# A change to a kernel

A Trainium2 kernel in Tile. Each change is traced through the code before it is run; then its result is given, and at the end why.

## The inputs

The reference program's inputs, by name, type and shape:

~~~text
x: float32 [8, 16, 256, 256]
L0_conv_weights: float32 [3, 3, 16, 8, 16]
L1_conv_base_weight: float32 [16, 16, 9, 9]
L1_conv_spline_weight: float32 [16, 16, 9, 9, 8]
L1_conv_spline_scaler: float32 [16, 16, 9, 9]
L1_conv_bias_weight: float32 [16]
L2_conv_Wq: float32 [256, 256]
L2_conv_bq: float32 [256]
L2_conv_Wk: float32 [256, 256]
L2_conv_bk: float32 [256]
L2_conv_Wv: float32 [256, 256]
L2_conv_bv: float32 [256]
L3_conv_weight: float32 [16, 16, 3, 3]
~~~

## The kernel

This version passes the check below. Parts that the changes do not touch are left out, as marked.

~~~python
from contextlib import ExitStack
import numpy as np
import concourse.bass as bass
import concourse.tile as tile
from concourse import mybir
from concourse._compat import with_exitstack
F32 = mybir.dt.float32
AF = mybir.ActivationFunctionType
ALU = mybir.AluOpType
AX = mybir.AxisListType
PSUM = bass.MemoryType.PSUM
DRAM = bass.MemoryType.DRAM
B, C, H, W = 8, 16, 256, 256
P = 128
# ... lines 15 to 31 stand in the diff
        "group": (lo[:, None] // 2 == lo[None, :] // 2) / 16.0,
        "same_lo": lo[:, None] == lo[None, :],
        "ones": np.ones((P, P)),
        "mean": np.full((P, P), 1.0 / P),
# ... lines 36 to 44 stand in the diff
    at = 0
    cols = []
    for name, a in parts.items():
        a = np.asarray(a, np.float32)
        _CONST[name] = (at, a.shape[1])
        at += a.shape[1]
        cols.append(a)
    return np.ascontiguousarray(np.concatenate(cols, 1))
def _ident3():
    a = np.zeros((R3 + 2, C, 3, C, R3), np.float32)
    for c in range(C):
        for r in range(R3):
            a[r + 1, c, 1, c, r] = 1.0
    return a.reshape(P, 3 * C * R3)
def _embedding():
    n = 256
    pos = np.arange(C * n, dtype=np.float32)[:, None]
    step = np.float32(-(np.log(10000.0) / n))
    div = np.exp(np.arange(0, n, 2, dtype=np.float32) * step).astype(np.float32)
    ang = (pos * div).astype(np.float32)
    emb = np.zeros((C * n, n), np.float32)
    emb[:, 0::2] = np.sin(ang)
    emb[:, 1::2] = np.cos(ang)
    emb = emb.reshape(C, 2, P, 2, 8, 16)
# ... lines 69 to 81 stand in the diff
    main = np.zeros((8, C, 9, 3, 8, C), np.float32)
    edge = np.zeros((8, C, 9, 3, 2, 2, C), np.float32)
    for ro in range(8):
        for dh in range(3):
            ri = ro + dh - 1
            if 0 <= ri < 8:
                main[ri, :, :, :, ro] = bt[:, :, dh]
    edge[7, :, :, :, 0, 0] = bt[:, :, 0]
    edge[0, :, :, :, 1, 1] = bt[:, :, 2]
    main = main.reshape(P, 9 * 3 * P)
    edge = edge.reshape(P, 9 * 3 * 64)
    b1 = np.tile(bias, 8).reshape(P, 1)
    qk = np.concatenate([wq.T, wk.T], 1).reshape(2, P, 512).transpose(1, 0, 2)
    v = wv.T.reshape(2, P, 256).transpose(1, 0, 2)
    bqk = np.broadcast_to(np.concatenate([bq, bk]), (P, 512))
    b2v = bv.reshape(2, P).T
    l3 = np.zeros((R3 + 2, C, 3, C, R3), np.float32)
    for dh in range(3):
        for dw in range(3):
            for ro in range(R3):
                l3[ro + dh, :, dw, :, ro] = w3[:, :, 2 - dh, 2 - dw].T
    l3 = l3.reshape(P, 3 * C * R3)
    made = dict(l0=l0, sw=sw, sc=sc, main=main, edge=edge, b1=b1, qk=qk, v=v, bqk=bqk, b2v=b2v, l3=l3)
    return {k: np.ascontiguousarray(a, np.float32) for k, a in made.items()}
class _Net:
    def __init__(self, ctx, tc, d, out):
        self.tc, self.nc, self.d, self.out = tc, tc.nc, d, out
        self.const = ctx.enter_context(tc.tile_pool(name="const", bufs=1))
        self.dram = ctx.enter_context(tc.tile_pool(name="scratch", bufs=1, space=DRAM))
        nc = self.nc
        nc.scalar.preload_act_table_set("natural_log_exp_and_others")
        n = d["consts"].shape[1]
# ... lines 114 to 119 stand in the diff
    def rstd(self, pool, var, name):
        nc = self.nc
        n = var.shape[1]
        v = pool.tile([P, n], F32, name=f"{name}_v")
        nc.vector.tensor_scalar(v, var, EPS, None, ALU.add)
        r = pool.tile([P, n], F32, name=f"{name}_r")
        nc.scalar.activation(r, v, AF.Ln)
        nc.scalar.activation(r, r, AF.Exp, scale=-0.5)
        t = pool.tile([P, n], F32, name=f"{name}_t")
        nc.vector.tensor_tensor(t, r, r, ALU.mult)
        nc.vector.tensor_tensor(t, t, v, ALU.mult)
        nc.vector.tensor_scalar(t, t, -0.5, 1.5, ALU.mult, ALU.add)
        nc.vector.tensor_tensor(r, r, t, ALU.mult)
        return r
    def combine(self, pool, psum, avg, mean, var, name):
        nc = self.nc
        n = mean.shape[1]
        ps = psum.tile([P, n], F32, name=f"{name}_pm", tag="gn")
        nc.tensor.matmul(ps, avg, mean, start=True, stop=True)
        m = pool.tile([P, n], F32, name=f"{name}_m")
        nc.vector.tensor_copy(m, ps)
        e = pool.tile([P, n], F32, name=f"{name}_e")
        nc.vector.tensor_tensor(e, mean, m, ALU.subtract)
        nc.vector.tensor_tensor(e, e, e, ALU.mult)
        nc.vector.tensor_tensor(e, e, var, ALU.add)
        ps2 = psum.tile([P, n], F32, name=f"{name}_pv", tag="gn")
        nc.tensor.matmul(ps2, avg, e, start=True, stop=True)
        return m, self.rstd(pool, ps2, name)
    def by_channel(self, pool, psum, m, r, name, sel="same_lo"):
        nc = self.nc
        dg = pool.tile([P, 2, 8], F32, name=f"{name}_dg_{sel}")
        nc.vector.tensor_scalar(dg[:, 0, :], self.k["hi8"], m, None, ALU.mult)
        nc.vector.tensor_scalar(dg[:, 1, :], self.k["hi8"], r, None, ALU.mult)
        ps = psum.tile([P, 2, 8], F32, name=f"{name}_pb_{sel}", tag="gn")
        nc.tensor.matmul(ps, self.k[sel], dg, start=True, stop=True)
        out = self.const.tile([P, 2, 8], F32, name=f"{name}_bc_{sel}")
        nc.vector.tensor_copy(out, ps)
        return out
    def stats_bc(self, st, name, sels=("same_lo",)):
        nc, tc = self.nc, self.tc
        with tc.tile_pool(name=f"{name}_sb", bufs=1) as pool, tc.tile_pool(
            name=f"{name}_ps", bufs=1, space=PSUM
        ) as psum:
            mv = pool.tile([P, 2], F32, name=f"{name}_mv")
            nc.vector.bn_aggr(mv, st.rearrange("p n s -> p (n s)"))
            m, r = self.combine(pool, psum, self.k["pair"], mv[:, 0:1], mv[:, 1:2], name)
            return [self.by_channel(pool, psum, m, r, name, sel) for sel in sels]
    def stats0(self):
        nc, tc = self.nc, self.tc
        x = self.d["x"].rearrange("b c h w -> (b c) (h w)")
        n, cols = 16, 4096
        with tc.tile_pool(name="s0", bufs=3) as pool, tc.tile_pool(name="s0s", bufs=1) as one:
            st = one.tile([P, n * 8, 6], F32, name="st0")
            for i in range(n):
                t = pool.tile([P, cols], F32, name="xs")
# ... lines 175 to 352 stand in the diff
            while todo or going:
                if todo and turn % APART == 0:
                    going.append(one_tile(todo.pop(0)))
                turn += 1
                going = [g for g in going if next(g, "end") != "end"]
            return stats
    def layer1(self, bc, bc8, images=range(B), strips=range(16)):
        nc, tc = self.nc, self.tc
        with ExitStack() as st:
            one = st.enter_context(tc.tile_pool(name="l1_one", bufs=1))
            tw = one.tile([P, 4, 3, 2, C], F32, name="tw")
            wm = one.tile([P, 3, 4, 2 * C], F32, name="wm")
            we = one.tile([P, 3, 2, 2 * C], F32, name="we")
            with tc.tile_pool(name="l1_w", bufs=1) as pool:
                sw = pool.tile([P, 9, 9 * C], F32, name="sw")
                nc.sync.dma_start(out=sw.rearrange("p m f -> p (m f)"), in_=self.d["sw"])
                sc = pool.tile([P, 9, 9 * C], F32, name="sc")
                nc.sync.dma_start(out=sc.rearrange("p m f -> p (m f)"), in_=self.d["sc"])
                main = pool.tile([P, 9, 3 * P], F32, name="main")
                nc.sync.dma_start(out=main.rearrange("p m f -> p (m f)"), in_=self.d["main"])
                edge = pool.tile([P, 9, 3 * 64], F32, name="edge")
                nc.sync.dma_start(out=edge.rearrange("p m f -> p (m f)"), in_=self.d["edge"])
                nc.vector.tensor_tensor(sw, sw, sc, ALU.mult)
                ws = pool.tile([P, 3, 3, C], F32, name="ws")
                wf = ws.rearrange("p h w o -> p (h w o)")
                nc.vector.tensor_reduce(wf, sw.rearrange("p m f -> p f m"), AX.X, ALU.add)
                nc.vector.tensor_scalar(wf, wf, 1.0 / 6.0, None, ALU.mult)
# ... lines 380 to 383 left out
                nc.vector.tensor_reduce(
                    wm.rearrange("p w q m -> p (w q m)"), main.rearrange("p m f -> p f m"), AX.X, ALU.add
                )
                nc.vector.tensor_reduce(
                    we.rearrange("p w q m -> p (w q m)"), edge.rearrange("p m f -> p f m"), AX.X, ALU.add
                )
            nc.scalar.preload_act_table_set("silu_and_others")
            io = st.enter_context(tc.tile_pool(name="l1_io", bufs=2))
            mid = st.enter_context(tc.tile_pool(name="l1_mid", bufs=2))
            psum = st.enter_context(tc.tile_pool(name="l1_ps", bufs=4, space=PSUM))
            b1 = one.tile([P, 1], F32, name="b1")
            nc.sync.dma_start(out=b1, in_=self.d["b1"])
            sd = one.tile([P, 8], F32, name="sd")
            nc.vector.tensor_scalar(sd, bc8[:, 1, :], 1.0 / GRID_H, None, ALU.mult)
            bd = one.tile([P, 8], F32, name="bd")
            nc.vector.tensor_tensor(bd, bc8[:, 0, :], sd, ALU.mult)
            bz = one.tile([P, 8], F32, name="bz")
            nc.vector.tensor_tensor(bz, bc[:, 0, :], bc[:, 1, :], ALU.mult)
            nc.vector.tensor_scalar(bz, bz, -1.0, None, ALU.mult)
            nc.vector.tensor_scalar(bd, bd, -1.0, self.k["centre"], ALU.mult, ALU.add)
            two = one.tile([P, 1], F32, name="two")
            nc.vector.memset(two, 2.0)
            def bases(pool, out, d):
                shape = list(d.shape)
                h = pool.tile(shape, F32, name="h")
                nc.scalar.activation(h, d, AF.Relu, bias=two, scale=-1.0)
                e = pool.tile(shape, F32, name="e")
                nc.vector.tensor_scalar(e, d, 1.0, 1.0, ALU.min, ALU.subtract)
                nc.scalar.activation(h, h, AF.Square)
                g = pool.tile(shape, F32, name="g")
                nc.scalar.activation(g, e, AF.Square, scale=2.0)
                nc.vector.scalar_tensor_tensor(h, d, 2.0, h, ALU.subtract, ALU.mult)
                nc.vector.tensor_tensor(g, g, e, ALU.mult)
                nc.vector.tensor_tensor(out, g, h, ALU.subtract)
            d0 = one.tile([P, 1], F32, name="d0")
            nc.scalar.activation(d0, self.k["centre"], AF.Abs)
            z0 = one.tile([P, 1], F32, name="z0")
            bases(one, z0, d0)
            zrow = one.tile([P, WP], F32, name="zrow")
            nc.vector.tensor_copy(zrow, z0.to_broadcast([P, WP]))
            ring = []
            for i in range(4):
                t = one.tile([P, 8, 2, WP], F32, name=f"bases{i}")
                for col in (0, WP - 1):
                    nc.vector.tensor_copy(
                        t[:, :, :, col : col + 1].rearrange("p r k o -> p (r k) o"),
                        z0.unsqueeze(1).to_broadcast([P, 16, 1]),
                    )
                ring.append(t)
            sring = []
            for i in range(4):
                s = one.tile([P, 2, WP], F32, name=f"silu{i}")
                nc.vector.memset(s, 0.0)
                sring.append(s)
            stats = self.const.tile([P, 8, 16, 6], F32, name="st2")
            def features(b, j):
                i = b * 16 + j
                t = ring[i % 4]
                x = self.x1[j, b]
                res = io.tile([P, 2, W], F32, name="res1", bufs=4)
                nc.sync.dma_start(
                    out=res.rearrange("p k w -> p (k w)"), in_=x.rearrange("c r k w -> r c (k w)")
                )
                for half in range(2):
                    rs = slice(half * 4, half * 4 + 4)
                    d = io.tile([P, 4, 2, W], F32, name="d", bufs=5)
                    nc.sync.dma_start(
                        out=d.rearrange("p r k w -> p (r k w)"),
                        in_=x[:, rs].rearrange("c r k w -> c (r k w)").unsqueeze(1).to_broadcast([C, 8, 8 * W]),
                    )
                    nc.scalar.activation(d, d, AF.Abs, bias=bd[:, b : b + 1], scale=sd[:, b : b + 1])
                    bases(mid, t[:, rs, :, 1 : 1 + W], d)
                nc.scalar.activation(
                    sring[i % 4][:, :, 1 : 1 + W], res, AF.Silu, bias=bz[:, b : b + 1], scale=bc[:, 1, b : b + 1]
                )
                return res
            def conv_strip(b, j, res):
                i = b * 16 + j
                cur = ring[i % 4]
                up = ring[(i - 1) % 4][:, 7, 1, :] if j else zrow
                down = ring[(i + 1) % 4][:, 0, 0, :] if j < 15 else zrow
                s, above, below = sring[i % 4], sring[(i - 1) % 4], sring[(i + 1) % 4]
                ps = psum.tile([P, 2, W], F32, name="ps")
                def mm(n, k, lhs, rhs, start=False, stop=False):
                    out = ps[32 * n : 32 * n + 32]
# ... lines 469 to 471 left out
                for q in (1, 2, 0, 3):
                    for dx in range(3):
                        lhs = tw[:, q, dx].rearrange("p r o -> p (r o)")
                        cols = slice(dx, dx + W)
                        for n in range(4):
# ... lines 477 to 483 left out
                            else:
                                mm(n, None, lhs, cur[:, r, :, cols], start=q == 1 and dx == 0)
                for dx in range(3):
                    cols = slice(dx, dx + W)
                    if j:
                        mm(0, 0, we[:, dx, 0], above[:, 1, cols])
                    mm(3, 0, we[:, dx, 1], s[:, 1, cols])
                    mm(0, 1, we[:, dx, 0], s[:, 0, cols])
                    if j < 15:
                        mm(3, 1, we[:, dx, 1], below[:, 0, cols])
                for dx in range(3):
                    for n in range(4):
                        mm(n, None, wm[:, dx, n], s[:, :, dx : dx + W], stop=dx == 2)
                y = io.tile([P, 16, 2, 16], F32, name="y1")
                for k in range(2):
                    nc.vector.scalar_tensor_tensor(
                        y[:, :, k, :],
                        ps[:, k].rearrange("p (n j) -> p n j", j=16),
                        b1,
                        res[:, k].rearrange("p (n j) -> p n j", j=16),
                        ALU.add,
                        ALU.add,
# ... lines 506 to 512 left out
            res = {todo[0]: features(*todo[0])}
# ... lines 514 to 518 left out
    def stats2(self, st):
        nc, tc = self.nc, self.tc
        with tc.tile_pool(name="g2_sb", bufs=1) as pool, tc.tile_pool(name="g2_ps", bufs=1, space=PSUM) as psum:
            mv = pool.tile([P, 2, 8], F32, name="g2_mv")
# ... lines 523 to 533 left out
            ps = psum.tile([P, 256], F32, name="g2_pb", tag="gn")
# ... lines 535 to 538 left out
    def layer2(self, bc, images=range(B), channels=range(C)):
        nc, tc = self.nc, self.tc
        with ExitStack() as st:
            one = st.enter_context(tc.tile_pool(name="l2_one", bufs=1))
            load = st.enter_context(tc.tile_pool(name="l2_load", bufs=2))
            mid = st.enter_context(tc.tile_pool(name="l2_mid", bufs=2))
            psum = st.enter_context(tc.tile_pool(name="l2_ps", bufs=2, space=PSUM))
            wqk = one.tile([P, 2, 512], F32, name="wqk")
            nc.sync.dma_start(out=wqk, in_=self.d["qk"])
            wv = one.tile([P, 2, 256], F32, name="wv2")
# ... lines 549 to 553 left out
            emb = one.tile([P, 2, C, 256], F32, name="emb")
            nc.sync.dma_start(out=emb, in_=self.d["emb"])
            stats = self.const.tile([P, P, 6], F32, name="st3")
            for b in images:
                x2 = self.x2[b]
                pt = load.tile([P, 2, 8, C, 32], F32, name="pt")
                for hn in range(16):
                    at = hn % 8 * 16
                    nc.sync.dma_start(
                        out=pt[at : at + 16, hn // 8].rearrange("n r c f -> n (r c) f"),
                        in_=x2[hn].rearrange("r c n k j -> n (r c) (k j)"),
                    )
                for c in channels:
                    if c % 8 == 0:
                        res = load.tile([P, 8, 16, 2, 16], F32, name="res2")
                        nc.sync.dma_start(
                            out=res.rearrange("p c n k j -> p (c n k j)"),
                            in_=x2[:, :, c : c + 8].rearrange("h r c n k j -> (h r) (c n k j)"),
                        )
                    self.attend(mid, psum, b, c, pt, res, emb, wqk, wv, bqk, bv, bc, stats)
                nc.sync.dma_start(out=self.x3[b][0:1], in_=self.x3[b][H : H + 1])
                nc.sync.dma_start(out=self.x3[b][H + 1 : H + 4], in_=self.x3[b][1:4])
            return stats
    def attend(self, mid, psum, b, c, pt, res, emb, wqk, wv, bqk, bv, bc, stats):
        nc = self.nc
        t = mid.tile([P, 2, 8, 32], F32, name="t")
        nc.vector.tensor_scalar(
            t, pt[:, :, :, c, :], bc[:, 0, b, c : c + 1], bc[:, 1, b, c : c + 1], ALU.subtract, ALU.mult
        )
        t = t.rearrange("p h r f -> p h (r f)")
        nc.gpsimd.tensor_tensor(t, t, emb[:, :, c, :], ALU.add)
        qk = mid.tile([P, 2, 512], F32, name="qk")
        for k in range(2):
            ps = psum.tile([P, 512], F32, name="pqk")
            for n in range(2):
                nc.tensor.matmul(ps, t[:, n, k * P : (k + 1) * P], wqk[:, n, :], start=n == 0, stop=n == 1)
            nc.vector.tensor_tensor(qk[:, k, :], ps, bqk, ALU.add)
        pv = psum.tile([P, 2, 256], F32, name="pv")
        vt = mid.tile([P, 2, 2, 2, 8, 8], F32, name="vt")
        for k in range(2):
            for n in range(2):
                nc.tensor.matmul(pv[:, k], wv[:, n, k * P : (k + 1) * P], t[:, n, :], start=n == 0, stop=n == 1)
        for k in range(2):
            src = pv[:, k].rearrange("p (r i o s) -> p o i r s", r=8, i=2, o=2)
            for o in range(2):
                nc.scalar.activation(vt[:, k, o], src[:, o], AF.Identity, bias=bv[:, k : k + 1])
        ps = psum.tile([P, 2, 256], F32, name="psc")
        for k in range(2):
            for n in range(2):
                nc.tensor.matmul(
                    ps[:, k],
# ... lines 605 to 610 left out
        nc.scalar.activation(a, ps, AF.Sigmoid, scale=1.0 / 16.0)
# ... lines 612 to 617 left out
        y = mid.tile([P, 2, 16, 16], F32, name="y2", bufs=3)
        nc.vector.tensor_tensor(
            y,
            po.rearrange("p o (n j) -> p o n j", j=16),
            res[:, c % 8].rearrange("p n k j -> p k n j"),
            ALU.add,
        )
        y = y.rearrange("p o n j -> p o (n j)")
        i = b * C + c
        nc.vector.bn_stats(stats[:, i, :], y.rearrange("p o w -> p (o w)"))
        rows = self.x3[b][1 : 1 + H, c].rearrange("(h k r) w -> k h r w", k=2, r=8)
        for k in range(2):
            nc.sync.dma_start(out=rows[k], in_=y[:, k])
    def stats3(self, st):
        nc, tc = self.nc, self.tc
        with tc.tile_pool(name="g3_sb", bufs=1) as pool, tc.tile_pool(name="g3_ps", bufs=1, space=PSUM) as psum:
            mv = pool.tile([P, 2, P], F32, name="g3_mv")
            for i in range(P):
                nc.vector.bn_aggr(mv[:, :, i], st[:, i])
            pm = psum.tile([P, P], F32, name="g3_pm0", tag="gn")
            nc.tensor.matmul(pm, self.k["mean"], mv[:, 0], start=True, stop=True)
            e = pool.tile([P, P], F32, name="g3_e0")
            nc.vector.tensor_tensor(e, mv[:, 0], pm, ALU.subtract)
            nc.vector.tensor_tensor(e, e, e, ALU.mult)
            nc.vector.tensor_tensor(e, e, mv[:, 1], ALU.add)
            own = pool.tile([P, 2], F32, name="g3_own")
            for i, a in enumerate((mv[:, 0], e)):
                pc = psum.tile([P, 1], F32, name="g3_pc", tag="gn")
                nc.tensor.matmul(pc, a, self.k["mean"][:, 0:1], start=True, stop=True)
                nc.vector.tensor_copy(own[:, i : i + 1], pc)
            m, r = self.combine(pool, psum, self.k["pair"], own[:, 0:1], own[:, 1:2], "g3")
            return self.by_channel(pool, psum, m, r, "g3")
    def layer3(self, bc, images=range(B)):
        nc, tc = self.nc, self.tc
        m3, groups, G = C * R3, -(-H // R3), 16
        with ExitStack() as st:
            one = st.enter_context(tc.tile_pool(name="l3_one", bufs=1))
            io = st.enter_context(tc.tile_pool(name="l3_io", bufs=4))
            psum = st.enter_context(tc.tile_pool(name="l3_ps", bufs=6, space=PSUM))
            w = one.tile([P, 3, m3], F32, name="w3")
            nc.sync.dma_start(out=w.rearrange("p t m -> p (t m)"), in_=self.d["l3"])
            nm = one.tile([P, 8], F32, name="nm3")
            nc.vector.tensor_tensor(nm, bc[:, 0, :], bc[:, 1, :], ALU.mult)
            nc.vector.tensor_scalar(nm, nm, -1.0, None, ALU.mult)
            bias = one.tile([m3, 8], F32, name="bias3")
            pb = psum.tile([m3, 8], F32, name="p3b", tag="p3b", bufs=1)
            for dw in range(3):
                nc.tensor.matmul(pb, w[:, dw, :], nm, start=dw == 0, stop=dw == 2)
            nc.vector.tensor_copy(bias, pb)
            for b in images:
                ws = io.tile([P, 3, m3], F32, name="ws3", bufs=2)
                nc.vector.scalar_tensor_tensor(
                    ws.rearrange("p t m -> p (t m)"),
                    w.rearrange("p t m -> p (t m)"),
                    bc[:, 1, b : b + 1],
                    self.k["ident3"],
                    ALU.mult,
                    ALU.add,
                )
                for g0 in range(0, groups, G):
                    n = min(G, groups - g0)
                    xs = io.tile([P, G, WP], F32, name="x3s")
                    at = self.x3[b][g0 * R3, 0]
                    nc.sync.dma_start(
                        out=xs[:, :n, 1 : 1 + W],
                        in_=bass.AP(tensor=at.tensor, offset=at.offset, ap=[[W, P], [R3 * C * W, n], [1, W]]),
                    )
                    nc.vector.tensor_copy(xs[:, :n, 0:1], xs[:, :n, W : W + 1])
                    nc.vector.tensor_copy(xs[:, :n, WP - 1 : WP], xs[:, :n, 1:2])
                    y = io.tile([m3, G, W], F32, name="y3")
                    for g in range(0, n, 2):
                        e = min(2, n - g)
                        ps = psum.tile([m3, 2, W], F32, name="p3s")
                        for dw in range(3):
                            nc.tensor.matmul(
                                ps[:, :e],
                                ws[:, dw, :],
                                xs[:, g : g + e, dw : dw + W],
                                start=dw == 0,
                                stop=dw == 2,
                            )
                        nc.scalar.activation(y[:, g : g + e], ps[:, :e], AF.Identity, bias=bias[:, b : b + 1])
                    yo = y.rearrange("(o r) g w -> r o g w", r=R3)
                    for r in range(R3):
                        k = min(n, -(-(H - r) // R3) - g0)
                        at = self.out[b, 0, g0 * R3 + r]
                        nc.scalar.dma_start(
                            out=bass.AP(tensor=at.tensor, offset=at.offset, ap=[[H * W, C], [R3 * W, k], [1, W]]),
                            in_=yo[r, :, :k],
                        )
# ... lines 708 to 714 stand in the diff
def _arrays(
    x,
    L0_conv_weights,
    L1_conv_base_weight,
    L1_conv_spline_weight,
    L1_conv_spline_scaler,
    L1_conv_bias_weight,
    L2_conv_Wq,
    L2_conv_bq,
    L2_conv_Wk,
    L2_conv_bk,
    L2_conv_Wv,
    L2_conv_bv,
    L3_conv_weight,
):
    made = _layout(
        *map(
            np.asarray,
            (
# ... lines 734 to 748 left out
    return {"x": np.ascontiguousarray(x), "consts": _consts(), "emb": _embedding(), **made}
def kernel(**inputs):
    import concourse.bacc as bacc
    from concourse.bass_utils import run_bass_kernel_spmd
# ... lines 753 to 757 left out
    out = nc.dram_tensor("out_0_dram", (B, C, H, W), F32, kind="ExternalOutput").ap()
# ... lines 759 to 762 left out
~~~

## The check

Each version is built for the chip and then run in the instruction-level simulator with its race detector on. The run must end, and the outputs must be finite and agree with the reference within bounds. A version can fail by a data race, a semaphore race, a deadlock, NaN or inf, wrong values, a read of memory that it has not written, or a refusal by the build. The simulator fills memory that was never written with NaN and refuses most reads of bytes that still belong to an earlier tile. Tile gives a tile its slot at its first write; tiles of one tag take their slots in the order in which the code first writes them, while other ready work may be reordered; a deadlock over slots is found when the kernel is built. The race detector takes semaphore waits and drains, with what follows from them, as order. Queue order serves between TensorE's matmuls and transposes, except in the row-tile case below; on another engine it does not order a compute instruction's write after an earlier compute instruction's read, whatever the distance. It also counts as data races, when nothing orders them, two engines on one PSUM bank and 32-partition quadrant, reads included; two matmuls from different row tiles of one tiling mode into one bank and quadrant; and two Pool instructions in which different Q7 cores both read or both write the same 16 partitions, the cores being counted from each operand's start partition. A wait on an engine's compute instruction covers its earlier compute instructions. Most reads of SBUF or PSUM bytes last written under another tensor's name are refused, padding included.

## Change 1, to the kernel above

~~~diff
--- before.py
+++ after.py
@@ -15,17 +15,29 @@
 WP = W + 2
 GRID_H = 0.4
 EPS = 1e-5
-APART = 5
+TILES = H // 4
+APART = 6
 R3 = 6
 _CONST = {}
 def _consts():
     p = np.arange(P)
     hi, lo = p // 16, p % 16
-    q = np.arange(64)
-    sel = np.stack([a * 8 + hi[:, None] == q[None, :] for a in range(8)], 1)
-    fold = np.stack([k * 16 + lo[:, None] == q[None, :] for k in range(4)], 1)
-    unfold = np.zeros((P, 4, P), np.float32)
-    unfold[:64] = fold.transpose(2, 1, 0)
+    fold = np.stack([h * 16 + lo[:, None] == np.arange(32)[None, :] for h in range(2)], 1)
+    unfold = np.zeros((4, 2, C, 2, 4, P), np.float32)
+    for h in range(2):
+        for k in range(4):
+            unfold[k, h, :, h, k] = np.arange(C)[:, None] == lo[None, :]
+    sel = np.stack([a * 8 + hi[:, None] == np.arange(32)[None, :] for a in range(4)], 1)
+    spread = np.zeros((2, B, 8, B - 1, 8, C), np.float32)
+    for a in range(B - 1):
+        for b in range(8):
+            spread[:, a, b, a, b] = 1.0
+    diff = np.zeros((B, C, C, B), np.float32)
+    for i in range(C):
+        for a in range(B - 1):
+            diff[a, i, i, a] = 1.0
+            diff[B - 1, i, i, a] = -1.0
+        diff[:, i, i, B - 1] = 1.0 / B
     parts = {
         "ident": np.eye(P),
         "pair": 0.5 * (p[:, None] // 2 == p[None, :] // 2),
@@ -36,9 +48,11 @@
         "same_c8": lo[:, None] == p[None, :] // 8,
         "hi8": hi[:, None] == np.arange(8)[None, :],
         "row0": p[:, None] == np.arange(16)[None, :],
-        "fold": fold.reshape(P, 4 * 64),
-        "unfold": unfold.reshape(P, 4 * P),
-        "sel": sel.reshape(P, 8 * 64),
+        "fold": fold.reshape(P, 2 * 32),
+        "unfold": unfold.reshape(P, 8 * P),
+        "sel": sel.reshape(P, 4 * 32),
+        "diff": diff.reshape(P, P),
+        "spread": spread.reshape(P, 7 * P),
         "centre": -(p[:, None] % 8 - 3.5),
         "ident3": _ident3(),
     }
@@ -69,13 +83,13 @@
     return np.ascontiguousarray(emb.transpose(2, 1, 0, 4, 3, 5)).reshape(P, 2, C, n)
 def _layout(w0, bw, sw, sc, bias, wq, bq, wk, bk, wv, bv, w3):
     w0 = w0.reshape(3, 3, C, P)
-    l0 = np.zeros((4, 2, C, 2, 2, P), np.float32)
+    l0 = np.zeros((2, 2, 4, C, 2, P), np.float32)
     for j in range(2):
         for kh in range(3):
-            l0[j + kh, 0, :, j, 0] = w0[kh, 0]
-            l0[j + kh, 1, :, j, 0] = w0[kh, 1]
-            l0[j + kh, 0, :, j, 1] = w0[kh, 2]
-    l0 = l0.reshape(P, 4 * P)
+            for dx in range(2):
+                l0[0, dx, j + kh, :, j] = w0[kh, dx]
+                l0[1, dx, j + kh, :, j] = w0[kh, 2]
+    l0 = l0.reshape(2, P, 2 * P).transpose(1, 0, 2)
     sw = sw.transpose(1, 4, 2, 3, 0).reshape(P, 81 * C)
     sc = np.broadcast_to(sc.transpose(1, 2, 3, 0).reshape(C, 1, 81 * C), (C, 8, 81 * C)).reshape(P, 81 * C)
     bt = bw.transpose(1, 2, 3, 0).reshape(C, 9, 3, 3, C)
@@ -114,6 +128,7 @@
         ct = self.const.tile([P, n], F32, name="ct")
         nc.sync.dma_start(out=ct, in_=d["consts"])
         self.k = {name: ct[:, at : at + w] for name, (at, w) in _CONST.items()}
+        self.d0 = self.dram.tile([(H + 2) * P * WP + 16], F32, name="d0")
         self.x1 = self.dram.tile([16, B, C, 8, 2, W], F32, name="x1")
         self.x2 = [self.dram.tile([16, 8, C, 16, 2, 16], F32, name=f"x2_{b}") for b in range(B)]
         self.x3 = [self.dram.tile([H + 4, C, W], F32, name=f"x3_{b}") for b in range(B)]
@@ -175,178 +190,211 @@
                 nc.sync.dma_start(out=t, in_=x[:, i * cols : (i + 1) * cols])
                 for j in range(8):
                     nc.vector.bn_stats(st[:, i * 8 + j, :], t[:, j * 512 : (j + 1) * 512])
-            return self.stats_bc(st, "g0")[0]
-    def squash(self, pool, psum, s, name):
-        nc = self.nc
-        sq = pool.tile([P, 512], F32, name="sq", tag="q_sq")
-        nc.scalar.activation(sq, s, AF.Square)
-        n2 = psum.tile([64, P], F32, name="n2", tag="n2", bufs=2)
-        fold = self.k["fold"].rearrange("p (k m) -> p k m", k=4)
-        for k in range(4):
-            nc.tensor.matmul(n2, fold[:, k, :], sq[:, k * P : (k + 1) * P], start=k == 0, stop=k == 3)
-        m = pool.tile([64, P], F32, name="m", tag="q_m")
-        nc.vector.tensor_scalar(m, n2, 1e-18, None, ALU.max)
-        f = pool.tile([64, P], F32, name="f", tag="q_f")
-        nc.scalar.activation(f, m, AF.Ln)
-        nc.scalar.activation(f, f, AF.Exp, scale=0.5)
-        r = pool.tile([64, P], F32, name="r", tag="q_r")
-        nc.vector.reciprocal(r, f)
-        nc.vector.tensor_tensor(r, r, m, ALU.mult)
-        nc.vector.tensor_tensor(f, f, r, ALU.add)
-        nc.vector.tensor_scalar(m, m, 2.0, 2.0, ALU.mult, ALU.add)
-        nc.vector.reciprocal(m, m)
-        nc.vector.tensor_tensor(f, f, m, ALU.mult)
-        fb = psum.tile([P, 512], F32, name="fb", tag="n2", bufs=2)
-        unfold = self.k["unfold"].rearrange("p (k m) -> p k m", k=4)
-        for k in range(4):
-            nc.tensor.matmul(fb[:, k * P : (k + 1) * P], unfold[:64, k, :], f, start=True, stop=True)
-        p = pool.tile([P, 512], F32, name=name, tag=f"q_{name}")
-        nc.vector.tensor_tensor(p, s, fb, ALU.mult)
-        return p
-    def route(self, pools, v, p, name):
-        nc = self.nc
-        big, small, psum = pools
-        bc = p.unsqueeze(1).to_broadcast([P, 8, 512])
-        pr = big.tile([P, 8, 512], F32, name="pr", tag="big")
-        nc.vector.tensor_tensor(pr, v, bc, ALU.mult)
-        pl = psum.tile([64, 512], F32, name="pl", tag="cv", bufs=3)
-        sel = self.k["sel"].rearrange("p (a m) -> p a m", a=8)
-        for a in range(8):
-            nc.tensor.matmul(pl, sel[:, a, :], pr[:, a, :], start=a == 0, stop=a == 7)
-        ls = small.tile([64, 512], F32, name="ls")
-        nc.scalar.copy(ls, pl)
-        yield
-        lg = psum.tile([P, 4, 8, 8], F32, name="lg", tag="lg", bufs=2)
-        for k in range(4):
-            nc.tensor.transpose(
-                lg[:, k].rearrange("p a b -> p (a b)"), ls[:, k * P : (k + 1) * P], self.k["ident"][:64, :64]
-            )
-        mx = small.tile([P, 4, 8], F32, name="mx")
-        nc.vector.tensor_reduce(mx, lg.rearrange("p k a b -> p k b a"), AX.X, ALU.max)
-        e = small.tile([P, 4, 8, 8], F32, name="e")
-        nc.vector.tensor_tensor(e, lg, mx.unsqueeze(2).to_broadcast([P, 4, 8, 8]), ALU.subtract)
-        nc.scalar.activation(e, e, AF.Exp)
-        sm = small.tile([P, 4, 8], F32, name="sm")
-        nc.vector.tensor_reduce(sm, e.rearrange("p k a b -> p k b a"), AX.X, ALU.add)
-        nc.vector.reciprocal(sm, sm)
-        nc.vector.tensor_tensor(e, e, sm.unsqueeze(2).to_broadcast([P, 4, 8, 8]), ALU.mult)
-        rt = psum.tile([64, 512], F32, name="rt", tag="rt", bufs=1)
-        for k in range(4):
-            nc.tensor.transpose(
-                rt[:, k * P : (k + 1) * P], e[:, k].rearrange("p a b -> p (a b)"), self.k["ident"]
-            )
-        rs = small.tile([64, 512], F32, name="rs")
-        nc.scalar.copy(rs, rt)
-        rd = self.dram.tile([8, 8, 512], F32, name="rd", bufs=3)
-        nc.sync.dma_start(out=rd.rearrange("a b x -> (a b) x"), in_=rs)
-        wv = big.tile([P, 8, 512], F32, name="wv", tag="big")
-        for b in range(B):
-            nc.sync.dma_start(
-                out=wv[b * 16 : b * 16 + 16], in_=rd[:, b, :].unsqueeze(0).to_broadcast([16, 8, 512])
-            )
-        yield
-        nc.vector.tensor_tensor(wv, wv, v, ALU.mult)
-        nc.vector.tensor_tensor(wv[:, 0:4], wv[:, 0:4], wv[:, 4:8], ALU.add)
-        nc.vector.tensor_tensor(wv[:, 0:2], wv[:, 0:2], wv[:, 2:4], ALU.add)
-        s = small.tile([P, 512], F32, name=name)
-        nc.vector.tensor_tensor(s, wv[:, 0], wv[:, 1], ALU.add)
-        yield
-        return s
-    def layer0(self, bc, tiles=range(128)):
+            with tc.tile_pool(name="g0_ps", bufs=1, space=PSUM) as psum:
+                mv = one.tile([P, 2], F32, name="g0_mv")
+                nc.vector.bn_aggr(mv, st.rearrange("p n s -> p (n s)"))
+                m, r = self.combine(one, psum, self.k["pair"], mv[:, 0:1], mv[:, 1:2], "g0")
+                wd = self.const.tile([P, P], F32, name="wd")
+                nc.vector.tensor_scalar(wd, self.k["diff"], r, None, ALU.mult)
+                pb = psum.tile([P, 1], F32, name="g0_pb", tag="gn")
+                nc.tensor.matmul(pb, wd, m, start=True, stop=True)
+                bd = self.const.tile([P, 1], F32, name="bd0")
+                nc.vector.tensor_scalar(bd, pb, -1.0, None, ALU.mult)
+                return wd, bd
+    def layer0(self, wd, bd, tiles=range(TILES)):
         nc, tc = self.nc, self.tc
-        x = self.d["x"]
-        xf = x.rearrange("b c h w -> (b c) (h w)")
+        xf = self.d["x"].rearrange("b c h w -> (b c) (h w)")
+        last = B - 1
         with ExitStack() as st:
             one = st.enter_context(tc.tile_pool(name="l0_one", bufs=1))
             io = st.enter_context(tc.tile_pool(name="l0_io", bufs=2))
-            big = st.enter_context(tc.tile_pool(name="l0_big", bufs=3))
+            big = st.enter_context(tc.tile_pool(name="l0_big", bufs=2))
             small = st.enter_context(tc.tile_pool(name="l0_small", bufs=2))
             psum = st.enter_context(tc.tile_pool(name="l0_ps", bufs=1, space=PSUM))
             w = one.tile([P, 2, 2, P], F32, name="w0")
-            nc.sync.dma_start(out=w.rearrange("p j k m -> p (j k m)"), in_=self.d["l0"])
-            stats = self.const.tile([P, 128, 6], F32, name="st1")
-            mean = bc[:, 0, :].unsqueeze(2)
-            rstd = bc[:, 1, :].unsqueeze(2)
+            nc.sync.dma_start(out=w.rearrange("p s j m -> p (s j m)"), in_=self.d["l0"].rearrange("p s f -> p (s f)"))
+            tiny = one.tile([P, 1], F32, name="tiny")
+            nc.vector.memset(tiny, 1e-18)
+            stats = self.const.tile([P, 2 * TILES, 6], F32, name="st1")
+            ident = self.k["ident"]
+            fold = self.k["fold"].rearrange("p (h m) -> p h m", h=2)
+            unfold = self.k["unfold"].rearrange("p (h k m) -> p h k m", h=2, k=4)
+            sel = self.k["sel"].rearrange("p (a m) -> p a m", a=4)
+            spread = self.k["spread"].rearrange("p (a m) -> p a m", a=last)
+            ROW = P * WP
             ring = []
-            for i in range(3):
-                t = one.tile([P, 8, WP], F32, name=f"raw{i}")
-                nc.vector.tensor_copy(t, mean.to_broadcast([P, 8, WP]))
+            for i in range(2):
+                t = one.tile([P, 4, WP], F32, name=f"dn{i}")
+                nc.vector.memset(t, 0.0)
                 ring.append(t)
+            for row in (0, H + 1):
+                nc.sync.dma_start(
+                    out=self.d0[row * ROW : row * ROW + ROW].rearrange("(p w) -> p w", p=P), in_=ring[0][:, 0, :]
+                )
+            nc.sync.dma_start(out=self.d0[(H + 2) * ROW :].unsqueeze(0), in_=ring[0][0:1, 0, 0:16])
+            def prepare(i):
+                xs = io.tile([P, 2, 512], F32, name="xs", bufs=2)
+                nc.sync.dma_start(out=xs.rearrange("p h x -> p (h x)"), in_=xf[:, i * 1024 : i * 1024 + 1024])
+                t = ring[i % 2]
+                for h in range(2):
+                    ps = psum.tile([P, 2, W], F32, name="pd", tag="cv", bufs=2)
+                    nc.tensor.matmul(ps.rearrange("p r w -> p (r w)"), wd, xs[:, h], start=True, stop=True)
+                    nc.scalar.activation(t[:, 2 * h : 2 * h + 2, 1 : 1 + W], ps, AF.Identity, bias=bd)
+                at = (1 + 4 * i) * ROW
+                nc.scalar.dma_start(
+                    out=self.d0[at : at + 4 * ROW].rearrange("(r p w) -> p r w", r=4, p=P), in_=t
+                )
             def load(i):
-                h = 2 * i
-                raw = ring[i % 3]
-                for r in range(4):
-                    row = h - 1 + r
-                    if not 0 <= row < H:
-                        at = slice(r * 32, r * 32 + 32)
-                        nc.vector.tensor_copy(raw[at], mean[at].to_broadcast([32, 8, WP]))
-                        continue
+                out = []
+                for h in range(2):
+                    t = io.tile([P, 8 * WP], F32, name="kt", bufs=2)
                     for dx in range(2):
-                        at = r * 32 + dx * 16
+                        at = (4 * i + 2 * h) * ROW + dx
                         nc.sync.dma_start(
-                            out=raw[at : at + 16, :, 1 - dx : 1 - dx + W],
-                            in_=x[:, :, row, :].rearrange("a c w -> c a w"),
+                            out=t[dx * 64 : dx * 64 + 64],
+                            in_=self.d0[at : at + 4 * ROW].rearrange("(p f) -> p f", f=8 * WP),
                         )
-                res = io.tile([P, 512], F32, name="res", bufs=4)
-                nc.sync.dma_start(out=res, in_=xf[:, h * W : h * W + 512])
-                xn = io.tile([P, 8, WP], F32, name="xn")
-                nc.gpsimd.tensor_tensor(xn, raw, mean.to_broadcast([P, 8, WP]), ALU.subtract)
-                nc.gpsimd.tensor_tensor(xn, xn, rstd.to_broadcast([P, 8, WP]), ALU.mult)
-                x4 = io.tile([P, 4, WP], F32, name="x4")
-                nc.gpsimd.tensor_tensor(x4, xn[:, 0:4], xn[:, 4:8], ALU.add)
-                nc.gpsimd.tensor_tensor(x4[:, 0:2], x4[:, 0:2], x4[:, 2:4], ALU.add)
-                nc.gpsimd.tensor_tensor(x4[:, 0], x4[:, 0], x4[:, 1], ALU.add)
-                return xn, x4, res
+                    out.append(t.rearrange("p (a w) -> p a w", a=8))
+                res = io.tile([P, 2, 512], F32, name="res", bufs=2)
+                nc.sync.dma_start(out=res.rearrange("p h x -> p (h x)"), in_=xf[:, i * 1024 : i * 1024 + 1024])
+                return out, res
+            def votes(t, v, h, j):
+                for g in range(2):
+                    ps = [psum.tile([P, 2, W], F32, name="cv", bufs=2) for _ in range(2)]
+                    for n in range(2):
+                        a = 4 * g + 2 * n
+                        nc.tensor.matmul(ps[n], w[:, 0, j, :], t[:, a : a + 2, 0:W], start=True, stop=False)
+                    for n in range(2):
+                        a = 4 * g + 2 * n
+                        at = slice(n * 64, n * 64 + 64)
+                        nc.tensor.matmul(
+                            ps[n], w[at, 1, j, :], t[at, a : a + 2, 2 - n : 2 - n + W], start=False, stop=True
+                        )
+                    for n in range(2):
+                        a = 4 * g + 2 * n
+                        nc.scalar.copy(v[:, a : a + 2, h, j * W : j * W + W], ps[n])
+            def squash(s):
+                n2 = psum.tile([P, P], F32, name="n2", tag="fb")
+                for h in range(2):
+                    sq = small.tile([P, 512], F32, name="sq")
+                    nc.scalar.activation(sq, s[:, h], AF.Square)
+                    for k in range(4):
+                        nc.tensor.matmul(
+                            n2[32 * k : 32 * k + 32],
+                            fold[:, h, :],
+                            sq[:, k * P : k * P + P],
+                            start=h == 0,
+                            stop=h == 1,
+                        )
+                t = small.tile([P, P], F32, name="t")
+                nc.scalar.activation(t, n2, AF.Ln, bias=tiny)
+                nc.scalar.activation(t, t, AF.Exp, scale=0.5)
+                u = small.tile([P, P], F32, name="u")
+                nc.scalar.activation(u, t, AF.Square)
+                den = small.tile([P, P], F32, name="den")
+                nc.vector.scalar_tensor_tensor(den, n2, 1.0, t, ALU.add, ALU.mult)
+                nc.vector.tensor_tensor(u, u, n2, ALU.add)
+                nc.vector.reciprocal(den, den)
+                f = small.tile([P, P], F32, name="f")
+                nc.vector.scalar_tensor_tensor(f, u, 0.5, den, ALU.mult, ALU.mult)
+                return f
+            def factor(f, h):
+                fb = psum.tile([P, 512], F32, name="fb")
+                for k in range(4):
+                    nc.tensor.matmul(fb[:, k * P : k * P + P], unfold[:, h, k, :], f, start=True, stop=True)
+                return fb
+            def logits(v, s, f, p1, first):
+                pl = psum.tile([P, 512], F32, name="pl", tag="m")
+                for h in range(2):
+                    p = factor(f, h)
+                    nc.vector.tensor_tensor(p, s[:, h], p, ALU.mult)
+                    if first:
+                        nc.scalar.copy(p1[:, h], p)
+                    else:
+                        nc.vector.tensor_tensor(p, p, p1[:, h], ALU.add)
+                    for a0, n in ((0, 4), (4, 3)):
+                        pr = big.tile([P, 4, 512], F32, name="pr")
+                        nc.vector.tensor_tensor(
+                            pr[:, :n], v[:, a0 : a0 + n, h], p.unsqueeze(1).to_broadcast([P, n, 512]), ALU.mult
+                        )
+                        at = 64 * h + 8 * a0
+                        for a in range(n):
+                            nc.tensor.matmul(
+                                pl[at : at + 32], sel[:, a, :], pr[:, a, :], start=a == 0, stop=a == n - 1
+                            )
+                ls = small.tile([P, 512], F32, name="ls")
+                nc.scalar.copy(ls, pl)
+                return ls
+            def softmax(ls):
+                lg = psum.tile([P, 8, 8, 8], F32, name="lg", tag="m")
+                for k in range(4):
+                    nc.tensor.transpose(
+                        lg[:, 2 * k : 2 * k + 2].rearrange("p k a b -> p (k a b)"), ls[:, k * P : k * P + P], ident
+                    )
+                mx = small.tile([P, 8, 8], F32, name="mx")
+                nc.vector.tensor_reduce(mx, lg.rearrange("p k a b -> p k b a"), AX.X, ALU.max)
+                e = small.tile([P, 8, 8, 8], F32, name="e")
+                nc.vector.tensor_tensor(e, lg, mx.unsqueeze(2).to_broadcast([P, 8, 8, 8]), ALU.subtract)
+                nc.scalar.activation(e, e, AF.Exp)
+                sm = small.tile([P, 8, 8], F32, name="sm")
+                nc.vector.tensor_reduce(sm, e.rearrange("p k a b -> p k b a"), AX.X, ALU.add)
+                nc.vector.reciprocal(sm, sm)
+                nc.vector.tensor_tensor(e, e, sm.unsqueeze(2).to_broadcast([P, 8, 8, 8]), ALU.mult)
+                rt = psum.tile([P, 512], F32, name="rt", tag="m")
+                for k in range(4):
+                    nc.tensor.transpose(
+                        rt[:, k * P : k * P + P], e[:, 2 * k : 2 * k + 2].rearrange("p k a b -> p (k a b)"), ident
+                    )
+                rs = small.tile([P, 512], F32, name="rs")
+                nc.scalar.copy(rs, rt)
+                return rs
+            def weighted(v, rs):
+                s = small.tile([P, 2, 512], F32, name="s", bufs=3)
+                for a in range(last):
+                    rb = psum.tile([P, 2, 512], F32, name="rb", bufs=2)
+                    for h in range(2):
+                        at = slice(64 * h, 64 * h + 64)
+                        nc.tensor.matmul(rb[:, h], spread[at, a, :], rs[at], start=True, stop=True)
+                    dd = small.tile([P, 2, 512], F32, name="dd", bufs=3)
+                    nc.vector.scalar_tensor_tensor(dd, rb, 1.0 / B, v[:, a], ALU.subtract, ALU.mult)
+                    nc.gpsimd.tensor_tensor(s, s if a else v[:, last], dd, ALU.add)
+                return s
             tiles = list(tiles)
-            loaded = {tiles[0]: load(tiles[0])}
             def one_tile(i):
-                h = 2 * i
-                if i + 1 in tiles:
-                    loaded[i + 1] = load(i + 1)
-                xn, x4, res = loaded.pop(i)
-                v = big.tile([P, 8, 512], F32, name="v", bufs=2)
-                for j in range(2):
-                    for a in range(0, 8, 2):
-                        cv = psum.tile([P, 2, W], F32, name="cv", tag="cv", bufs=3)
-                        for k in range(2):
-                            nc.tensor.matmul(
-                                cv,
-                                w[:, j, k, :],
-                                xn[:, a : a + 2, 2 * k : 2 * k + W],
-                                start=k == 0,
-                                stop=k == 1,
-                            )
-                        nc.scalar.copy(v[:, a : a + 2, j * W : (j + 1) * W], cv)
+                if i + 2 < TILES:
+                    prepare(i + 2)
+                kt, res = load(i)
+                yield
+                v = big.tile([P, 8, 2, 512], F32, name="v")
+                for h in range(2):
+                    for j in range(2):
+                        votes(kt[h], v, h, j)
+                        yield
+                s = v[:, last]
+                f = squash(s)
+                p1 = small.tile([P, 2, 512], F32, name="p1", bufs=1)
+                yield
+                for it in range(2):
+                    ls = logits(v, s, f, p1, it == 0)
                     yield
-                ms = psum.tile([P, 2, W], F32, name="ms", tag="n2", bufs=2)
-                for j in range(2):
-                    for k in range(2):
-                        nc.tensor.matmul(
-                            ms[:, j],
-                            w[:, j, k, :],
-                            x4[:, 0, 2 * k : 2 * k + W],
-                            start=k == 0,
-                            stop=k == 1,
-                        )
-                s1 = small.tile([P, 512], F32, name="s1")
-                nc.scalar.activation(s1, ms.rearrange("p j w -> p (j w)"), AF.Copy, scale=0.125)
-                pools = (big, small, psum)
-                p1 = self.squash(small, psum, s1, "p1")
-                yield
-                s2 = yield from self.route(pools, v, p1, "s2")
-                p2 = self.squash(small, psum, s2, "p2")
-                nc.vector.tensor_tensor(p2, p2, p1, ALU.add)
-                yield
-                s3 = yield from self.route(pools, v, p2, "s3")
-                p3 = self.squash(small, psum, s3, "p3")
-                y = io.tile([P, 512], F32, name="y")
-                nc.vector.tensor_tensor(y, p3, res, ALU.add)
-                nc.vector.bn_stats(stats[:, i, :], y)
-                r = h % 8
+                    rs = softmax(ls)
+                    yield
+                    s = weighted(v, rs)
+                    yield
+                    f = squash(s)
+                    yield
+                for h in range(2):
+                    fb = factor(f, h)
+                    nc.vector.tensor_tensor(s[:, h], s[:, h], fb, ALU.mult)
+                    nc.gpsimd.tensor_tensor(s[:, h], s[:, h], res[:, h], ALU.add)
+                    nc.vector.bn_stats(stats[:, 2 * i + h, :], s[:, h])
+                r = 4 * i % 8
                 nc.sync.dma_start(
-                    out=self.x1[h // 16, :, :, r : r + 2, h // 8 % 2, :].rearrange("b c r w -> (b c) r w"),
-                    in_=y.rearrange("p (r w) -> p r w", r=2),
-                )
+                    out=self.x1[i // 4, :, :, r : r + 4, i // 2 % 2, :].rearrange("b c r w -> (b c) r w"),
+                    in_=s.rearrange("p h (r w) -> p (h r) w", w=W),
+                )
+            for i in range(min(2, TILES)):
+                prepare(i)
             going = []
             todo = list(tiles)
             turn = 0
@@ -708,7 +756,7 @@
 @with_exitstack
 def net_kernel(ctx: ExitStack, tc: tile.TileContext, d: dict, out: bass.AP):
     net = _Net(ctx, tc, d, out)
-    st = net.layer0(net.stats0())
+    st = net.layer0(*net.stats0())
     st = net.layer1(*net.stats_bc(st, "g1", ("same_lo", "same_c8")))
     st = net.layer2(net.stats2(st))
     net.layer3(net.stats3(st))
~~~

### Trace

1. Hunks in order:
 - Constants: `TILES` is 64, `APART` is 6. `fold`, `unfold`, `sel` are reshaped; `diff` and `spread` are new.
 - Parts list: new widths 64, 1024, 128, 128, 896.
 - `_layout`: `l0` becomes [128, 2, 256].
 - `__init__`: flat DRAM tile `d0`.
 - `stats0`: returns `wd`, `bd` and opens a PSUM pool, tag `gn`.
 - `layer0`: rewritten over four rows per tile. PSUM tags are `cv`, `fb`, `m`, `rb`; SBUF tags include `kt`, `res`, `v`, `pr`, `s`, `dd`, `p1`; `x1` is written four rows at a time.
 - `net_kernel`: passes the pair on.

2. Are the constant shapes consistent? `unfold` has 4·2·16 = 128 rows and 2·4·128 columns. `spread` has 2·8·8 rows and 7·128 columns. `diff` is (8·16) by (16·8). Every reshape fits.

3. Does `stats0` give the right normalisation? Input partition (a, c) goes to output partition c·8+a. For a<7 the column is +1 at a and -1 at image 7; column 7 is 1/8 of all images. `wd` is `diff` scaled per input row by `r`, and `bd` is -(wdᵀ m), so `prepare` yields normalised differences and the mean. The three `gn` tiles use one slot in sequence: `g0_pm` is copied out, `g0_pv` is last read in `rstd`, then `g0_pb` follows.

4. Is all of `d0` written before it is read? ROW is 128·258 = 33024. `prepare(i)` writes padded rows 4i+1..4i+4, edge columns zero from the memset. Rows 0 and 257 come from `ring[0]`, and 16 tail elements start at row 258. `load(0)` reads rows 0..5 plus one element of row 6; prepares 0 and 1 cover rows 1..8. In the middle, `load(30)` reads rows 120..125 and one element of 126; prepare 31 ends at 128. `load(63)`, h=1, dx=1 starts at 254·ROW+1 and ends one element into the tail, which is written. The DRAM tile's dependencies order scalar-queue writes before sync-queue reads, since `prepare(i + 2)` and all earlier ones precede in code. Later prepares do not overlap rows already loaded.

5. Is the convolution right? `kt` partition is dx·64 + r·16 + c, because 8·WP elements per partition cut the source into (row, c). The K=128 matmul covers kw=0 and kw=1. For kw=2, n=0 reads columns 2..257 in the unshifted half; n=1 reads 1..256 in the shifted half. Both mean padded w+2, and `l0[1, dx]` has the same weights in both halves.

6. Do row tiles collide in PSUM? In `votes` the K=64 matmuls at rows 0 and 64 go to `ps[0]` and `ps[1]`, separate banks. The preceding K=128 matmul into each bank belongs to another tiling mode, so queue order serves. In `weighted`, h=0 and h=1 write separate halves of `rb`, each exactly one 2 KiB bank. Reuse waits on the Vector read.

7. PSUM space: `cv` 2 banks, `fb` 1, `m` 1, `rb` 2·2 = 4, eight in all. This needs the tag to follow `name`. The simultaneously live `bases{i}` tiles of a `bufs=1` pool in working code show that names separate slots.

8. Accumulation groups. `n2[32 * k : 32 * k + 32]` opens at h=0 and closes at h=1; the four groups lie in different quadrants. The Trainium skill's PSUM page says `first_mm` clears bits per bank and quadrant, so interleaving them is sound. `pl` starts at 0, 32, 64, 96, one closed group each. With n=3 rows 24..31 receive zeros, the right logit for the last capsule. The `fb` blocks never accumulate.

9. Arithmetic. Softmax needs only logit differences, so D_a·p suffices. The sum is mean + Σ(r_a − 1/8)·D_a, exactly `scalar_tensor_tensor(dd, rb, 1.0 / B, v[:, a], ...)` added onto `v[:, last]`. In `squash`, 0.5(t² + n2)/((1 + n2)t) matches the old refined form; n2=0 leaves t near 1e-9, so no division by zero. Index (k, h, c) of `n2` matches `unfold`, and (h, a, b) of `rt` matches `spread`.

10. Operands. `p` is PSUM fp32, written by VectorE, with one PSUM input in each op. Pool ops touch only `s`, `v`, `dd`, `res`, all SBUF and starting at partition 0, so no Q7 core crosses into another's partitions. Both-SBUF Vector operands start in quadrant 0.

11. Slots over the pipeline: `one_tile` has 14 yields, steps 0..14, starting every 6 turns. `v(i)` lives turns 6i+1 to 6i+12; `v(i+2)` starts at 6i+13. `kt` lives 0..4 and returns at 6. `p1` lives 6..10, next at 12. `f` is written at 5, 9, 13 and each lives one more turn. `s` lives 8..10 and 12..14 with three slots. All fit.

12. Does `res` with two slots deadlock? `res(i)` is read at turn 6i+14, but `load(i+2)` first writes its `res` at 6i+12. That DMA must be postponed. Does anything tile i still needs depend on it? Steps 12..14 of tile i need `rb`, `s`, `f`, `fb`; votes of i+2 need `kt` and `v`, not the new `res`. The new `res` is read first in step 14 of i+2. Other ready work may pass it, so there is no cycle, only a late load.

13. SBUF in `layer0`: const about 24.5 KB, one 10.3, io 32.9, big 81.9, small 50.2, near 200 KB of about 212,800 B. In `layer1` the constants grow by 3840 B and `wd` by 512: one 79,584, io 53,248, mid 49,152, const about 24,772, total 206,756 B, about 6 KB spare. Tiles on unprinted lines are not counted.

14. Output: row 4i maps to `x1[i // 4, ..., 4i % 8 .. +4, i // 2 % 2]`; i=63 gives 15, rows 4..7, k=1. `stats` fills 2i+h, 0..127, as `stats_bc` needs. ScalarE functions are Ln, Exp, Square, Identity and Copy. Whether a flat one-dimensional DRAM tile is accepted the Trainium skill does not say.

15. Weighing: no certain fault appears. The riskiest new access is the shifted `d0` read running one element past its rows, closed by the tail DMA to `self.d0[(H + 2) * ROW :]`. The two-slot `res` is next, closed by its only reader being step 14. A pass is expected; remaining doubt is a builder refusal or a slot stall.

Verdict before the run: it passes the check (chance of passing: 79 in 100).

### Result

The version passed the check.

## Why change 1 passed

A near version produced NaN or inf:

~~~text
NonfiniteError: d0_63 has 1 nan elements, 0.0007570251937984497%
~~~

From that version to this one:

~~~diff
--- before.py
+++ after.py
@@ -232,4 +232,5 @@
                     out=self.d0[row * ROW : row * ROW + ROW].rearrange("(p w) -> p w", p=P), in_=ring[0][:, 0, :]
                 )
+            nc.sync.dma_start(out=self.d0[(H + 2) * ROW :].unsqueeze(0), in_=ring[0][0:1, 0, 0:16])
             def prepare(i):
                 xs = io.tile([P, 2, 512], F32, name="xs", bufs=2)
~~~

The shifted copy was the easiest thing to break. `load` starts each `dx` half at `(4 * i + 2 * h) * ROW + dx` and always takes `4 * ROW` elements. With `i` = 63, `h` = 1, `dx` = 1 it starts at 254·ROW + 1, so its last element is index 258·ROW, the first one past padded rows 0 to 257. `prepare` and the two border DMAs write only those rows.

The added DMA into `self.d0[(H + 2) * ROW :]` fills the 16 tail elements with zeros from `ring[0]`.

The near version lacks exactly that line, and its message fits: one NaN element at 0.000757 % is 1 in 132096, and 4·33024 = 132096, the size of one such read.

The element lands in partition 127, `a` = 7, column 257. The full matmuls read columns 0 to 255, and the `n` = 1 half reads 1 to 256, so no matmul consumes it. What the line prevents is therefore a read of unwritten DRAM that the simulator reports; by the code, the outputs would not depend on it (not run on a chip). The deciding rule, NaN in memory never written, comes from the check's description and the message.

The trace in hindsight. Step 4 decided it: it followed `load(63)` to "one element into the tail, which is written", and step 15 named the same line as the riskiest point. No step's conclusion is false. Recounted: 14 yields, eight PSUM banks and 3840 bytes of constant growth. In `layer1` the printed tiles with padding come to 205,760 B, and to 206,784 B with 1024 B for a [P, 256] result of `stats2` whose lines are left out. Step 13's 206,756 B is about the second figure, so it does seem to count that one unprinted tile, although it says that none is counted; its conclusion, about 6 KB spare, stands.

The pass settles, for build and simulator, the slot naming that step 7 inferred, the two-slot `res` of step 12, the SBUF room that step 13 could not total because of left-out lines, and the one-dimensional DRAM tile left open in step 14.

To carry over. When a change loads a shifted copy of a flat padded DRAM buffer with full-length reads, compute the last index of the last shifted load and find the write that covers it, even if no later instruction uses that element.
